# A complete hand-synchronised kernel for one attention-plus-MoE sandwich layer: QKV prologue, attention rounds and expert chunks interleaved across five engines

A Trainium2 kernel in raw Bass, reviewed for correctness before it was run.

## The reference

~~~python
import numpy as np
import jax
import jax.numpy as jnp
def _softmax(x, axis=-1):
    return jax.nn.softmax(x, axis=axis)
def _gelu(x):
    return jax.nn.gelu(x, approximate=True)
def _silu(x):
    return jax.nn.silu(x)
def _sigmoid(x):
    return jax.nn.sigmoid(x)
def _layernorm(x, axis=-1, eps=1e-05):
    m = jnp.mean(x, axis=axis, keepdims=True)
    v = jnp.var(x, axis=axis, keepdims=True)
    return (x - m) / jnp.sqrt(v + eps)
def _scatter_add(tgt, idx, src, axis=0):
    return tgt.at[idx].add(src)
def _segment_sum(src, seg, n):
    return jax.ops.segment_sum(src, seg, n)
kernel_name = 'mk_sandwich_d1_jaxref_r8_2fe901'
def setup_inputs(seed: int=0):
    np.random.seed(seed)
    _w = jnp.asarray
    def _L0_attn_setup():
        import jax, jax.numpy as jnp
        import numpy as np
        DIM = 128
        HEADS = 16
        HEAD_DIM = DIM // HEADS
        THRESH = 0.29514
        SHARP = 15.0
        LN_EPS = 1e-05
        NORM_EPS = 1e-12
        def _l2norm(t):
            n = jnp.sqrt(jnp.sum(t * t, axis=-1, keepdims=True))
            return t / jnp.maximum(n, NORM_EPS)
        key = jax.random.key(seed)
        ks = jax.random.split(key, 8)
        s = 1.0 / np.sqrt(DIM)
        sg = 1.0 / np.sqrt(HEAD_DIM)
        return {'x': jax.random.normal(ks[0], (2, 256, DIM), dtype=jnp.float32), 'Wq': jax.random.uniform(ks[1], (DIM, DIM), jnp.float32, -s, s), 'Wk': jax.random.uniform(ks[2], (DIM, DIM), jnp.float32, -s, s), 'Wv': jax.random.uniform(ks[3], (DIM, DIM), jnp.float32, -s, s), 'gq': jax.random.uniform(ks[4], (HEAD_DIM,), jnp.float32, -sg, sg), 'gk': jax.random.uniform(ks[5], (HEAD_DIM,), jnp.float32, -sg, sg), 'Wo': jax.random.uniform(ks[6], (DIM, DIM), jnp.float32, -s, s), 'bo': jax.random.uniform(ks[7], (DIM,), jnp.float32, -s, s), 'ln_w': jnp.ones((DIM,), jnp.float32), 'ln_b': jnp.zeros((DIM,), jnp.float32)}
    _L0_attn_in = _L0_attn_setup()
    def _L0_ffn_setup():
        import jax, jax.numpy as jnp
        import numpy as np
        B, S, D, F, E, K = (4, 256, 128, 512, 8, 2)
        FS = 128
        LN_EPS = 1e-05
        def _swiglu(x, gu_w, dn_w):
            gate, up = jnp.split(x @ gu_w, 2, axis=-1)
            gate = jnp.clip(gate, -10.0, 10.0)
            return jax.nn.silu(gate) * up @ dn_w
        key = jax.random.key(seed)
        ks = jax.random.split(key, 6)
        s = 0.02
        return {'x': jax.random.normal(ks[0], (B, S, D), jnp.float32), 'ln_gamma': jnp.ones((D,), jnp.float32), 'ln_beta': jnp.zeros((D,), jnp.float32), 'router_w': jax.random.normal(ks[1], (D, E), jnp.float32) * s, 'gate_up_w': jax.random.normal(ks[2], (E, D, 2 * F), jnp.float32) * s, 'down_w': jax.random.normal(ks[3], (E, F, D), jnp.float32) * s, 'shared_gate_up_w': jax.random.normal(ks[4], (D, 2 * FS), jnp.float32) * s, 'shared_down_w': jax.random.normal(ks[5], (FS, D), jnp.float32) * s}
    _L0_ffn_in = _L0_ffn_setup()
    _d = {'L0_attn_x': _L0_attn_in['x'], 'L0_attn_Wq': _L0_attn_in['Wq'], 'L0_attn_Wk': _L0_attn_in['Wk'], 'L0_attn_Wv': _L0_attn_in['Wv'], 'L0_attn_gq': _L0_attn_in['gq'], 'L0_attn_gk': _L0_attn_in['gk'], 'L0_attn_Wo': _L0_attn_in['Wo'], 'L0_attn_bo': _L0_attn_in['bo'], 'L0_attn_ln_w': _L0_attn_in['ln_w'], 'L0_attn_ln_b': _L0_attn_in['ln_b'], 'L0_ffn_ln_gamma': _L0_ffn_in['ln_gamma'], 'L0_ffn_ln_beta': _L0_ffn_in['ln_beta'], 'L0_ffn_router_w': _L0_ffn_in['router_w'], 'L0_ffn_gate_up_w': _L0_ffn_in['gate_up_w'], 'L0_ffn_down_w': _L0_ffn_in['down_w'], 'L0_ffn_shared_gate_up_w': _L0_ffn_in['shared_gate_up_w'], 'L0_ffn_shared_down_w': _L0_ffn_in['shared_down_w']}
    _x0 = _d['L0_attn_x']
    _d['L0_attn_x'] = jax.random.normal(jax.random.fold_in(jax.random.key(seed), 1), (1, 2048, 128), dtype=_x0.dtype)
    del _x0
    return _d
def reference(L0_attn_x, L0_attn_Wq, L0_attn_Wk, L0_attn_Wv, L0_attn_gq, L0_attn_gk, L0_attn_Wo, L0_attn_bo, L0_attn_ln_w, L0_attn_ln_b, L0_ffn_ln_gamma, L0_ffn_ln_beta, L0_ffn_router_w, L0_ffn_gate_up_w, L0_ffn_down_w, L0_ffn_shared_gate_up_w, L0_ffn_shared_down_w):
    def _L0_attn_ref(x, Wq, Wk, Wv, gq, gk, Wo, bo, ln_w, ln_b):
        import jax, jax.numpy as jnp
        import numpy as np
        DIM = 128
        HEADS = 16
        HEAD_DIM = DIM // HEADS
        THRESH = 0.29514
        SHARP = 15.0
        LN_EPS = 1e-05
        NORM_EPS = 1e-12
        def _l2norm(t):
            n = jnp.sqrt(jnp.sum(t * t, axis=-1, keepdims=True))
            return t / jnp.maximum(n, NORM_EPS)
        B, T, D = x.shape
        mu = jnp.mean(x, axis=-1, keepdims=True)
        var = jnp.mean((x - mu) ** 2, axis=-1, keepdims=True)
        x_norm = (x - mu) / jnp.sqrt(var + LN_EPS) * ln_w + ln_b
        def split_heads(t):
            return t.reshape(B, T, HEADS, HEAD_DIM).transpose(0, 2, 1, 3)
        q = _l2norm(split_heads(x_norm @ Wq))
        k = _l2norm(split_heads(x_norm @ Wk))
        v = split_heads(x @ Wv)
        align = jnp.einsum('bhtd,bhsd->bhts', q, k)
        resonance = jax.nn.sigmoid((align - THRESH) * SHARP)
        gate_q = jnp.einsum('bhtd,d->bht', q, gq)
        gate_k = jnp.einsum('bhsd,d->bhs', k, gk)
        modulation = resonance * gate_q[..., :, None] * gate_k[..., None, :]
        collapse = jnp.einsum('bhts,bhsd->bhtd', modulation, v)
        collapse = collapse.transpose(0, 2, 1, 3).reshape(B, T, D)
        return collapse @ Wo + bo
    def _L0_ffn_ref(x, ln_gamma, ln_beta, router_w, gate_up_w, down_w, shared_gate_up_w, shared_down_w):
        import jax, jax.numpy as jnp
        import numpy as np
        B, S, D, F, E, K = (4, 256, 128, 512, 8, 2)
        FS = 128
        LN_EPS = 1e-05
        def _swiglu(x, gu_w, dn_w):
            gate, up = jnp.split(x @ gu_w, 2, axis=-1)
            gate = jnp.clip(gate, -10.0, 10.0)
            return jax.nn.silu(gate) * up @ dn_w
        b, s, d = x.shape
        xf = x.reshape(-1, d)
        mu = jnp.mean(xf, axis=-1, keepdims=True)
        var = jnp.var(xf, axis=-1, keepdims=True)
        xn = (xf - mu) * jax.lax.rsqrt(var + LN_EPS) * ln_gamma + ln_beta
        logits = xn @ router_w
        probs = jax.nn.softmax(logits, axis=-1)
        topv, topi = jax.lax.top_k(probs, K)
        topv = topv / jnp.sum(topv, axis=-1, keepdims=True)
        comb = jnp.sum(jax.nn.one_hot(topi, E, dtype=xn.dtype) * topv[..., None], axis=1)
        out = jnp.zeros_like(xf)
        for e in range(E):
            out = out + comb[:, e:e + 1] * _swiglu(xn, gate_up_w[e], down_w[e])
        out = out + _swiglu(xn, shared_gate_up_w, shared_down_w)
        return out.reshape(b, s, d)
    x = L0_attn_x
    x = x + _layernorm(_L0_attn_ref(_layernorm(x, axis=-1), L0_attn_Wq, L0_attn_Wk, L0_attn_Wv, L0_attn_gq, L0_attn_gk, L0_attn_Wo, L0_attn_bo, L0_attn_ln_w, L0_attn_ln_b), axis=-1)
    x = x + _layernorm(_L0_ffn_ref(_layernorm(x, axis=-1), L0_ffn_ln_gamma, L0_ffn_ln_beta, L0_ffn_router_w, L0_ffn_gate_up_w, L0_ffn_down_w, L0_ffn_shared_gate_up_w, L0_ffn_shared_down_w), axis=-1)
    return x
_drawn_inputs = setup_inputs
def setup_inputs(seed=0):
    import zlib
    import numpy as np
    out = dict(_drawn_inputs(seed))
    spreads = {'L0_attn_ln_w': (1.0, 0.2),
     'L0_attn_ln_b': (0.0, 0.1),
     'L0_ffn_ln_gamma': (1.0, 0.2),
     'L0_ffn_ln_beta': (0.0, 0.1)}
    factors = {}
    for name, (base, spread) in spreads.items():
        noise = np.random.default_rng([zlib.crc32(name.encode()), seed]).standard_normal(out[name].shape)
        drawn = base * np.exp(spread * noise) if base else spread * noise
        out[name] = jnp.asarray(drawn.astype(out[name].dtype))
    for name, factor in factors.items():
        out[name] = (out[name] * factor).astype(out[name].dtype)
    return out
~~~

## The kernel

A first version; none has passed the check yet.

The kernel computes QKV once per 512-token block, then runs 64 attention rounds per block. The feed-forward work of the previous block is folded into those rounds. Queries and keys are split into fp16 high and low parts, and the experts' gate and up weights into two float32r parts, so fast matmul formats keep close to fp32 accuracy. The routing weights of the two chosen experts come from a sigmoid of the logit difference, and all ordering uses monotone semaphores with counts computed from the loop index.

~~~python
from contextlib import ExitStack
import concourse.bass as bass
from concourse import mybir
P = 128
T = 2048
D = 128
H = 16
HD = D // H
SLOTS = 4
G = 4
NG = H // G
TB = 512
SUB = TB // P
NB = T // TB
ST = T // P
E = 8
F = 512
FC = F // P
NCH = E * FC + 1
GU = E * 2 * F + 2 * P
ROUNDS = NG * ST
SPL = 1024
NSPL = -(-GU // SPL)
THRESH, SHARP, EPS, NORM_EPS = 0.29514, 15.0, 1e-5, 1e-12
QK_SCALE = 64.0
RSQRT_MAGIC = 1597463007.0
F32 = mybir.dt.float32
F32R = mybir.dt.float32r
F16 = mybir.dt.float16
BF16 = mybir.dt.bfloat16
I32 = mybir.dt.int32
U32 = mybir.dt.uint32
ALU = mybir.AluOpType
ACT = mybir.ActivationFunctionType
AX_X = mybir.AxisListType.X
C_ID, C_MA, C_MB, C_IO = 0, P, 2 * P, 3 * P
V_LNW, V_LNB, V_GAM, V_BET, V_GQ, V_GK, V_BO = 0, 1, 2, 3, 4, 5, 5 + HD
NCONST, NVEC = 3 * P + E, 5 + HD + D
PRO_STEPS = 53
BLK_STEPS = 105
COMB_CHUNK = 1
def chunk_round(c):
    return 7 + int(c * 1.6)
COMB_ROUND = chunk_round(COMB_CHUNK)
def build(nc, x, wqkv, vecs, consts, ident16, wo, router, gu, down, out):
    ctx = ExitStack()
    with ctx:
        def sb(name, shape, dt=F32):
            return ctx.enter_context(nc.sbuf_tensor(name, shape, dt))
        def sem(name):
            return ctx.enter_context(nc.semaphore(name))
        x_sb = sb("x_sb", [P, ST, D])
        const_sb = sb("const_sb", [P, NCONST])
        vec_sb = sb("vec_sb", [P, NVEC])
        id16 = sb("id16", [P, P], F16)
        w_qkv = sb("w_qkv", [P, 3 * D])
        wo_sb = sb("wo_sb", [P, NG, D])
        rw_sb = sb("rw_sb", [P, E])
        lnb_all = sb("lnb_all", [P, P])
        b_qk = sb("b_qk", [P, 2 * D])
        gu_hi = sb("gu_hi", [P, GU], F32R)
        gu_lo = sb("gu_lo", [P, GU], F32R)
        down_sb = sb("down_sb", [P, NCH, D])
        vg = sb("vg", [P, ST, H, HD])
        kT = sb("kT", [P, NG, T], F16)
        qT = sb("qT", [P, NG, TB], F16)
        q_pad = sb("q_pad", [P, NG, G, TB], F16)
        res = sb("res", [P, 2, G, TB])
        coll = sb("coll", [P, NG, TB])
        gate_q = sb("gate_q", [P, TB])
        gq_parts = sb("gq_parts", [P, 8])
        gq16 = sb("gq16", [P, 3], BF16)
        gm_a = sb("gm_a", [P, P], BF16)
        gm_b = sb("gm_b", [P, P], BF16)
        gm_t = sb("gm_t", [P, P])
        sig_bias = sb("sig_bias", [P, 1])
        tok = sb("tok", [P, SUB, D])
        xn_hi = sb("xn_hi", [P, TB], F32R)
        xn_lo = sb("xn_lo", [P, TB], F32R)
        comb_all = sb("comb_all", [P, 2, TB])
        bst = sb("bst", [P, SUB, 6])
        mv = sb("mv", [P, SUB, 2])
        small = sb("small", [P, 8, SUB])
        logit = sb("logit", [P, SUB, E])
        top = sb("top", [P, SUB, 8])
        topi = sb("topi", [P, SUB, 8], U32)
        topf = sb("topf", [P, SUB, 2])
        pause = sb("pause", [P, 1])
        tdiff = sb("tdiff", [P, SUB])
        twt = sb("twt", [P, 2, SUB])
        hot = sb("hot", [P, 3, SUB, E])
        work = sb("work", [P, 12 * TB])
        gate_c = [work[:, n * TB:(n + 1) * TB] for n in (0, 1)]
        prod = [work[:, n * TB:(n + 1) * TB] for n in (2, 3)]
        sg = [work[:, n * TB:(n + 1) * TB] for n in (4, 5)]
        hid = [work[:, n * TB:(n + 1) * TB] for n in (6, 7)]
        x1 = work[:, 8 * TB:9 * TB].rearrange("p (s d) -> p s d", s=SUB)
        acc = work[:, 9 * TB:10 * TB]
        tmp = work[:, 10 * TB:11 * TB]
        xnT = work[:, 11 * TB:12 * TB]
        combT = tmp[0:E, :]
        raw_w = [work[:, n * SPL:(n + 1) * SPL] for n in (0, 1)]
        hT = work[:, 0:TB]
        raw = work[:, TB:4 * TB].rearrange("p (s n) -> p s n", s=SUB)
        qk = work[:, 4 * TB:6 * TB].rearrange("p (w n) -> p w n", w=2)
        sq = work[:, 6 * TB:8 * TB].rearrange("p (n d) -> p n d", d=HD)
        split = work[:, 8 * TB:12 * TB].bitcast(F16).rearrange(
            "p (w n s d) -> p w n s d", w=2, s=SLOTS, d=HD)
        ssq = sb("ssq", [P, 2, SUB * H])
        rn = sb("rn", [P, 2 * SUB * H])
        rn_t = sb("rn_t", [P, 2 * SUB * H])
        gk_s = sb("gk_s", [P, SUB * H])
        q_dram = nc.dram_tensor("q_dram", (NB, P, NG, TB), F16).ap()
        comb_dram = nc.dram_tensor("comb_dram", (E, TB), F32).ap()
        S = ctx.enter_context(nc.psum_tensor("S", [P, G, TB], F32))
        AV = ctx.enter_context(nc.psum_tensor("AV", [P, TB], F32))
        GB = ctx.enter_context(nc.psum_tensor("GB", [P, TB], F32))
        UB = ctx.enter_context(nc.psum_tensor("UB", [P, TB], F32))
        OB = ctx.enter_context(nc.psum_tensor("OB", [P, TB], F32))
        ident = const_sb[:, C_ID:C_ID + P]
        iota = const_sb[:, C_IO:C_IO + E]
        def col(n):
            return vec_sb[:, n:n + 1]
        in_x = sem("in_x")
        in_w = sem("in_w")
        in_down = sem("in_down")
        in_raw = [sem("in_raw0"), sem("in_raw1")]
        zeroed = sem("zeroed")
        setup = sem("setup")
        bias_mm = sem("bias_mm")
        pro = sem("pro")
        h_ready = sem("h_ready")
        hT_mm = sem("hT_mm")
        hT_ready = sem("hT_ready")
        qkv_mm = sem("qkv_mm")
        raw_ready = sem("raw_ready")
        qk_ready = sem("qk_ready")
        sq_ready = sem("sq_ready")
        unit_ready = sem("unit_ready")
        hi_ready = sem("hi_ready")
        lo_ready = sem("lo_ready")
        vg_ready = sem("vg_ready")
        qk_tr = sem("qk_tr")
        qk_copied = sem("qk_copied")
        q_saved = sem("q_saved")
        q_staged = [sem(f"q_staged{g}") for g in range(NG)]
        w_hi = sem("w_hi")
        w_lo = sem("w_lo")
        score_mm = sem("score_mm")
        sig_done = sem("sig_done")
        av_mm = sem("av_mm")
        gateb_mm = sem("gateb_mm")
        gateb_copied = sem("gateb_copied")
        coll_ready = sem("coll_ready")
        proj_mm = sem("proj_mm")
        blk = sem("blk")
        n2_ready = sem("n2_ready")
        n2_mm = sem("n2_mm")
        xn_ready = sem("xn_ready")
        router_mm = sem("router_mm")
        diff_ready = sem("diff_ready")
        twt_ready = sem("twt_ready")
        comb_ready = sem("comb_ready")
        combT_mm = sem("combT_mm")
        combT_ready = sem("combT_ready")
        comb_saved = sem("comb_saved")
        comb_in = [sem("comb_in0"), sem("comb_in1")]
        gate_mm = sem("gate_mm")
        up_mm = sem("up_mm")
        gate_clipped = sem("gate_clipped")
        prod_ready = sem("prod_ready")
        sg_ready = sem("sg_ready")
        hid_ready = sem("hid_ready")
        down_mm = sem("down_mm")
        acc_ready = sem("acc_ready")
        fin_mm = sem("fin_mm")
        fin_read = sem("fin_read")
        out_ready = sem("out_ready")
        out_saved = sem("out_saved")
        def rsqrt(link, v, y, t):
            link(nc.vector.tensor_scalar(t.bitcast(I32), v.bitcast(I32), 1, None, ALU.logical_shift_right))
            link(nc.vector.tensor_scalar(y.bitcast(I32), t.bitcast(I32), -1.0, RSQRT_MAGIC, ALU.mult, ALU.add))
            for _ in range(3):
                link(nc.vector.scalar_tensor_tensor(out=t, in0=y, scalar=-0.5, in1=y, op0=ALU.mult, op1=ALU.mult))
                link(nc.vector.tensor_tensor(t, t, v, ALU.mult))
                link(nc.vector.scalar_tensor_tensor(out=y, in0=t, scalar=1.5, in1=y, op0=ALU.add, op1=ALU.mult))
        class Steps:
            def __init__(self, eng, s, base):
                self.eng, self.s, self.base, self.n = eng, s, base, 0
            def count(self, ins):
                self.n += 1
                ins.then_inc(self.s, 1)
            def __call__(self, ins, alone=False):
                self.count(ins)
                self.eng.wait_ge(self.s, self.base + self.n)
                if alone:
                    self.eng.memset(pause[:], 0.0)
        def wait(eng, s, value):
            if not isinstance(value, int) or value > 0:
                eng.wait_ge(s, value)
        block = ctx.enter_context(nc.Block())
        @block.sync
        def _(sp):
            for j in range(NB):
                sp.dma_start(x_sb[:, j * SUB:(j + 1) * SUB, :], x[:, j * SUB:(j + 1) * SUB, :]).then_inc(in_x, 16)
            for dst, src in ((const_sb, consts), (vec_sb, vecs), (id16, ident16), (w_qkv, wqkv),
                             (wo_sb, wo), (rw_sb, router)):
                sp.dma_start(dst[:], src).then_inc(in_w, 16)
            sp.dma_start(down_sb[:], down).then_inc(in_down, 16)
            with sp.Fori(0, NB) as i:
                sp.wait_ge(qk_copied, i * 4 + 2)
                sp.dma_start(q_dram[bass.ds(i, 1)].rearrange("o p g t -> (o p) g t"), qT[:]).then_inc(q_saved, 16)
            sp.wait_ge(q_saved, 16 * NB)
            sp.wait_ge(qk_copied, 4 * NB)
            sp.wait_ge(vg_ready, NB)
            for n in range(NSPL):
                w = min(SPL, GU - n * SPL)
                if n >= 2:
                    sp.wait_ge(w_lo, n - 1)
                sp.dma_start(raw_w[n % 2][:, 0:w], gu[:, n * SPL:n * SPL + w]).then_inc(in_raw[n % 2], 16)
            def experts(i):
                sp.wait_ge(combT_ready, i)
                sp.dma_start(comb_dram, combT).then_inc(comb_saved, 16)
                sp.wait_ge(comb_saved, i * 16)
                for e in range(E):
                    if e >= 2:
                        sp.wait_ge(acc_ready, (i - 1) * (E + 1) + e - 1)
                    sp.dma_start(comb_all[:, e % 2, :], comb_dram[e, :].partition_broadcast(P)).then_inc(comb_in[e % 2], 16)
                sp.wait_ge(out_ready, i)
                sp.dma_start(out[:, bass.ds((i - 1) * SUB, SUB), :], tok[:]).then_inc(out_saved, 16)
            with sp.Fori(1, NB) as i:
                experts(i)
            experts(NB)
            sp.wait_ge(out_saved, 16 * NB)
            for g in range(NG):
                sp.wait_ge(q_staged[g], (NB + 1) * 5 * 16)
        @block.gpsimd
        def _(pool):
            nc.gpsimd.memset(q_pad[:].rearrange("p g j t -> p (g j t)").bitcast(F32), 0.0).then_inc(zeroed, 1)
            for n in range(NSPL):
                a, w = n * SPL, min(SPL, GU - n * SPL)
                pool.wait_ge(in_raw[n % 2], 16 * (n // 2 + 1))
                nc.gpsimd.tensor_scalar(gu_hi[:, a:a + w], raw_w[n % 2][:, 0:w], 1.0, 0.0, ALU.mult, ALU.add).then_inc(w_hi, 1)
                pool.wait_ge(w_hi, n + 1)
                nc.gpsimd.tensor_tensor(gu_lo[:, a:a + w], raw_w[n % 2][:, 0:w], gu_hi[:, a:a + w].bitcast(F32),
                                        ALU.subtract).then_inc(w_lo, 1)
            def experts(i):
                for c in range(NCH):
                    n = (i - 1) * NCH + c
                    pool.wait_ge(prod_ready, n + 1)
                    pool.wait_ge(sg_ready, n + 1)
                    wait(pool, down_mm, n - 1 if c >= 2 or not isinstance(i, int) or i > 1 else 0) if c >= 2 else (
                        pool.wait_ge(down_mm, (i - 1) * NCH))
                    nc.gpsimd.tensor_tensor(hid[c % 2], prod[c % 2], sg[c % 2], ALU.mult).then_inc(hid_ready, 1)
            with pool.Fori(1, NB) as i:
                experts(i)
            experts(NB)
        @block.scalar
        def _(act):
            with act.Fori(0, NB) as i:
                act.wait_ge(hT_mm, i + 1)
                nc.scalar.activation(hT, UB[:], ACT.Copy).then_inc(hT_ready, 1)
                for j in range(SUB):
                    act.wait_ge(qkv_mm, i * SUB + j + 1)
                    nc.scalar.activation(raw[:, j, :], (GB, OB)[j % 2][:, 0:3 * D], ACT.Copy).then_inc(raw_ready, 1)
                act.wait_ge(qk_ready, i * SUB + SUB)
                nc.scalar.activation(sq, qk.rearrange("p w n -> p (w n)").rearrange("p (n d) -> p n d", d=HD),
                                     ACT.Square).then_inc(sq_ready, 1)
                act.wait_ge(unit_ready, i + 1)
                for w, slots in ((0, slice(0, 3, 2)), (1, slice(0, 2))):
                    for part in (0, 1):
                        s = slots.start + part * (slots.step or 1)
                        nc.scalar.activation(split[:, w, :, s, :], qk[:, w, :].rearrange("p (n d) -> p n d", d=HD),
                                             ACT.Copy).then_inc(hi_ready, 1)
                for b in range(4):
                    dst = qT[:] if b < 2 else kT[:, :, bass.ds(i * TB, TB)]
                    g = 2 * (b % 2)
                    if b == 0:
                        act.wait_ge(q_saved, i * 16)
                    act.wait_ge(qk_tr, i * 4 + b + 1)
                    nc.scalar.activation(dst[:, g:g + 2, :], (UB, OB)[b % 2][:].bitcast(F16).rearrange("p (g t) -> p g t", g=2),
                                         ACT.Copy).then_inc(qk_copied, 1)
            act.wait_ge(q_saved, 16 * NB)
            act.wait_ge(zeroed, 1)
            def stage(b, g):
                src = q_dram[bass.ds(b, 1)].rearrange("o p g t -> (o p) g t") if not isinstance(b, int) else q_dram[b]
                for j in range(G):
                    r = slice(32 * j, 32 * j + 32)
                    act.dma_start(q_pad[r, g, j, :], src[r, g, :]).then_inc(q_staged[g], 16)
                act.dma_start(qT[:, g, :], src[:, g, :]).then_inc(q_staged[g], 16)
            for g in range(NG):
                stage(0, g)
            def silu(i, c):
                n = (i - 1) * NCH + c
                act.wait_ge(gate_clipped, n + 1)
                if c >= 2:
                    act.wait_ge(hid_ready, n - 1)
                nc.scalar.activation(sg[c % 2], gate_c[c % 2], ACT.Sigmoid).then_inc(sg_ready, 1)
            def top_weights(i):
                act.wait_ge(diff_ready, i)
                nc.scalar.activation(twt[:, 0, :], tdiff[:], ACT.Sigmoid, scale=-1.0).then_inc(twt_ready, 1)
                nc.scalar.activation(twt[:, 1, :], tdiff[:], ACT.Sigmoid).then_inc(twt_ready, 1)
            def rounds(i, experts):
                for k in range(ROUNDS):
                    for half in (0, 1):
                        act.wait_ge(score_mm, i * 2 * ROUNDS + 2 * k + half + 1)
                        if half == 0:
                            wait(act, av_mm, i * ROUNDS + k - 1)
                        nc.scalar.activation(
                            res[:, k % 2, 2 * half:2 * half + 2, :].rearrange("p h t -> p (h t)"),
                            S[:, 2 * half:2 * half + 2, :].rearrange("p h t -> p (h t)"), ACT.Sigmoid,
                            bias=sig_bias[:, 0:1], scale=SHARP / (QK_SCALE * QK_SCALE)).then_inc(sig_done, 1)
                    g, s = k // ST, k % ST
                    if s == 10:
                        act.wait_ge(gateb_mm, i * NG + g + 1)
                        wait(act, coll_ready, i * NG + g)
                        nc.scalar.activation(gate_q[:], GB[:], ACT.Copy, scale=1.0 / QK_SCALE).then_inc(gateb_copied, 1)
                    if s == 1 and g > 0:
                        act.wait_ge(score_mm, i * 2 * ROUNDS + 2 * g * ST)
                        act.wait_ge(gateb_mm, i * NG + g)
                        stage((i + 1) % NB, g - 1)
                    if experts:
                        if k == 7:
                            top_weights(i)
                        for c in range(NCH):
                            if chunk_round(c) == k:
                                silu(i, c)
                act.wait_ge(gateb_mm, i * NG + NG)
                stage((i + 1) % NB, NG - 1)
            act.wait_ge(setup, 1)
            rounds(0, False)
            with act.Fori(1, NB) as i:
                rounds(i, True)
            top_weights(NB)
            for c in range(NCH):
                silu(NB, c)
        @block.tensor
        def _(pe):
            pe.wait_ge(in_w, 6 * 16)
            pe.wait_ge(setup, 3)
            nc.tensor.matmul(GB[:, 0:2 * D], lnb_all[:], w_qkv[:, 0:2 * D], start=True, stop=True).then_inc(bias_mm, 1)
            pe.wait_ge(setup, 5)
            with pe.Fori(0, NB) as i:
                pe.wait_ge(h_ready, i * SUB + SUB)
                pe.wait_ge(qk_copied, i * 4)
                for j in range(SUB):
                    mm = nc.tensor.transpose(UB[:, j * P:(j + 1) * P], tok[:, j, :], ident)
                mm.then_inc(hT_mm, 1)
                pe.wait_ge(hT_ready, i + 1)
                for j in range(SUB):
                    if j >= 2:
                        pe.wait_ge(raw_ready, i * SUB + j - 1)
                    nc.tensor.matmul((GB, OB)[j % 2][:, 0:3 * D], hT[:, j * P:(j + 1) * P], w_qkv[:],
                                     start=True, stop=True).then_inc(qkv_mm, 1)
                pe.wait_ge(raw_ready, i * SUB + SUB)
                pe.wait_ge(hi_ready, i * 4 + 4)
                for b in range(4):
                    pe.wait_ge(lo_ready, i * 2 + b // 2 + 1)
                    if b >= 2:
                        pe.wait_ge(qk_copied, i * 4 + b - 1)
                    bank = (UB, OB)[b % 2][:].bitcast(F16)
                    for gg in (0, 1):
                        for j in range(SUB):
                            n = j * H + (2 * (b % 2) + gg) * G
                            mm = nc.tensor.transpose(
                                bank[:, gg * TB + j * P:gg * TB + (j + 1) * P],
                                split[:, b // 2, n:n + G, :, :].rearrange("p n s d -> p (n s d)"), id16[:])
                    mm.then_inc(qk_tr, 1)
            pe.wait_ge(qk_copied, 4 * NB)
            pe.wait_ge(vg_ready, NB)
            pe.wait_ge(in_down, 16)
            def scores(i, k):
                g, s = k // ST, k % ST
                if s == 0:
                    pe.wait_ge(q_staged[g], (i + 1) * 5 * 16)
                for j in range(G):
                    if j % 2 == 0:
                        wait(pe, sig_done, i * 2 * ROUNDS + 2 * k + j // 2 - 1)
                    mm = nc.tensor.matmul(S[:, j, :], kT[:, g, s * P:(s + 1) * P], q_pad[:, g, j, :], start=True, stop=True)
                    if j % 2 == 1:
                        mm.then_inc(score_mm, 1)
            def values(i, k):
                g, s = k // ST, k % ST
                if s == 0:
                    wait(pe, coll_ready, i * NG + g)
                for j in range(G):
                    if j % 2 == 0:
                        pe.wait_ge(sig_done, i * 2 * ROUNDS + 2 * k + j // 2 + 1)
                    mm = nc.tensor.matmul(AV[32 * j:32 * j + HD, :], vg[:, s, G * g + j, :], res[:, k % 2, j, :],
                                          start=s == 0, stop=s == ST - 1)
                mm.then_inc(av_mm, 1)
            def gate_rows(i, g, before):
                pe.wait_ge(*before)
                nc.tensor.matmul(GB[:], gm_a[:], qT[:, g, :], start=True, stop=False)
                nc.tensor.matmul(GB[:], gm_b[:], qT[:, g, :], start=False, stop=True).then_inc(gateb_mm, 1)
            def project(i):
                pe.wait_ge(coll_ready, i * NG)
                pe.wait_ge(gateb_copied, i * NG)
                for j in range(SUB):
                    for g in range(NG):
                        mm = nc.tensor.matmul(GB[:, j * D:(j + 1) * D], coll[:, g, j * P:(j + 1) * P], wo_sb[:, g, :],
                                              start=g == 0, stop=g == NG - 1)
                mm.then_inc(proj_mm, 1)
            def turn_tokens(i):
                pe.wait_ge(n2_ready, i)
                for j in range(SUB):
                    mm = nc.tensor.transpose(UB[:, j * P:(j + 1) * P], tok[:, j, :], ident)
                mm.then_inc(n2_mm, 1)
            def route(i):
                pe.wait_ge(xn_ready, i * 3)
                for j in range(SUB):
                    mm = nc.tensor.matmul(GB[:, j * E:(j + 1) * E], xnT[:, j * P:(j + 1) * P], rw_sb[:], start=True, stop=True)
                mm.then_inc(router_mm, 1)
            def turn_comb(i, gate_reader):
                pe.wait_ge(comb_ready, i)
                pe.wait_ge(*gate_reader)
                for j in range(SUB):
                    mm = nc.tensor.matmul(GB[0:E, j * P:(j + 1) * P], hot[:, 2, j, :], ident, start=True, stop=True)
                mm.then_inc(combT_mm, 1)
            def three_passes(bank, a):
                for n, (w, v) in enumerate(((gu_hi, xn_hi), (gu_hi, xn_lo), (gu_lo, xn_hi))):
                    mm = nc.tensor.matmul(bank[:], w[:, a:a + P], v[:], start=n == 0, stop=n == 2)
                return mm
            def gate_up(i, c, gate_reader):
                n = (i - 1) * NCH + c
                a, gap = (c // FC * 2 * F + c % FC * P, F) if c < E * FC else (E * 2 * F, P)
                pe.wait_ge(*gate_reader)
                three_passes(GB, a).then_inc(gate_mm, 1)
                if c >= 2:
                    hidden_out(i, c - 2)
                if c == 0:
                    pe.wait_ge(xn_ready, i * 3)
                else:
                    pe.wait_ge(prod_ready, n)
                three_passes(UB, a + gap).then_inc(up_mm, 1)
            def hidden_out(i, c):
                pe.wait_ge(hid_ready, (i - 1) * NCH + c + 1)
                if c % FC == 0:
                    pe.wait_ge(acc_ready, (i - 1) * (E + 1) + c // FC)
                nc.tensor.matmul(OB[:], down_sb[:, c, :], hid[c % 2], start=c % FC == 0,
                                 stop=c % FC == FC - 1 or c == NCH - 1).then_inc(down_mm, 1)
            def turn_out(i):
                pe.wait_ge(acc_ready, i * (E + 1))
                for j in range(SUB):
                    mm = nc.tensor.transpose(UB[:, j * P:(j + 1) * P], acc[:, j * P:(j + 1) * P], ident)
                mm.then_inc(fin_mm, 1)
            def extras(i, k, attention):
                g, s = k // ST, k % ST
                if k == 0:
                    project(i)
                if k == 4:
                    turn_tokens(i)
                if k == 5:
                    route(i)
            def chunk_at(i, k, gate_reader):
                for c in range(NCH):
                    if chunk_round(c) == k:
                        gate_up(i, c, gate_reader)
                        return gate_clipped, (i - 1) * NCH + c + 1
                return gate_reader
            def rounds(i, experts):
                reader = (diff_ready, i) if experts else (qk_copied, 4 * NB)
                for k in range(ROUNDS):
                    scores(i, k)
                    if experts:
                        extras(i, k, True)
                        reader = chunk_at(i, k, reader)
                        if k == COMB_ROUND:
                            turn_comb(i, reader)
                            reader = (combT_ready, i)
                        if k == chunk_round(NCH - 1) + 1:
                            hidden_out(i, NCH - 2)
                        if k == chunk_round(NCH - 1) + 2:
                            hidden_out(i, NCH - 1)
                        if k == ROUNDS - 1:
                            turn_out(i)
                    if k % ST == 9:
                        gate_rows(i, k // ST, reader)
                        reader = (gateb_copied, i * NG + k // ST + 1)
                    if k > 0:
                        values(i, k - 1)
                values(i, ROUNDS - 1)
            pe.wait_ge(setup, 8)
            rounds(0, False)
            pe.wait_ge(w_lo, NSPL)
            with pe.Fori(1, NB) as i:
                rounds(i, True)
            project(NB)
            turn_tokens(NB)
            route(NB)
            reader = (diff_ready, NB)
            for c in range(NCH):
                gate_up(NB, c, reader)
                reader = (gate_clipped, (NB - 1) * NCH + c + 1)
                if c == COMB_CHUNK:
                    turn_comb(NB, reader)
                    reader = (combT_ready, NB)
            hidden_out(NB, NCH - 2)
            hidden_out(NB, NCH - 1)
            turn_out(NB)
        @block.vector
        def _(dve):
            v = nc.vector
            v.memset(sig_bias[:], -SHARP * THRESH).then_inc(setup, 1)
            v.memset(AV[:], 0.0).then_inc(setup, 1)
            dve.wait_ge(in_w, 6 * 16)
            v.tensor_copy(lnb_all[:], col(V_LNB).to_broadcast([P, P])).then_inc(setup, 1)
            dve.wait_ge(bias_mm, 1)
            v.tensor_copy(b_qk[:], GB[:, 0:2 * D]).then_inc(setup, 1)
            v.tensor_scalar(w_qkv[:, 0:2 * D], w_qkv[:, 0:2 * D], col(V_LNW), None, ALU.mult).then_inc(setup, 1)
            v.tensor_copy(gq16[:, 0:1], col(V_GQ)).then_inc(setup, 1)
            dve.wait_ge(setup, 6)
            setup_n = Steps(dve, pro, 0)
            setup_n(v.tensor_tensor(gq_parts[:, 0:1], col(V_GQ), gq16[:, 0:1], ALU.subtract))
            setup_n(v.tensor_copy(gq16[:, 1:2], gq_parts[:, 0:1]))
            setup_n(v.tensor_tensor(gq_parts[:, 1:2], gq_parts[:, 0:1], gq16[:, 1:2], ALU.subtract))
            setup_n(v.tensor_copy(gq16[:, 2:3], gq_parts[:, 1:2]))
            setup_n(v.tensor_copy(gq_parts[:, 2:5], gq16[:, 0:3]))
            setup_n(v.tensor_scalar(gm_t[:], const_sb[:, C_MA:C_MA + P], gq_parts[:, 2:3], None, ALU.mult))
            v.scalar_tensor_tensor(out=gm_a[:], in0=const_sb[:, C_MB:C_MB + P], scalar=gq_parts[:, 3:4], in1=gm_t[:],
                                   op0=ALU.mult, op1=ALU.add).then_inc(setup, 1)
            v.tensor_scalar(gm_b[:], const_sb[:, C_MA:C_MA + P], gq_parts[:, 4:5], None, ALU.mult).then_inc(setup, 1)
            SETUP = setup_n.n
            dve.wait_ge(in_x, 16 * NB)
            s_var, s_r1, s_r2, s_t, s_v2 = (small[:, n, :] for n in range(5))
            def stats(link, src):
                for j in range(SUB):
                    ins = v.bn_stats(bst[:, j, :], src(j))
                    if j < SUB - 1:
                        link.count(ins)
                    else:
                        link(ins, alone=True)
                for j in range(SUB):
                    ins = v.bn_aggr(mv[:, j, :], bst[:, j, :])
                    if j < SUB - 1:
                        link.count(ins)
                    else:
                        link(ins)
            def twice(link):
                link(v.tensor_scalar(s_var, mv[:, :, 1], EPS, None, ALU.add))
                rsqrt(link, s_var, s_r1, s_t)
                link(v.tensor_tensor(s_t, s_r1, s_r1, ALU.mult))
                link(v.tensor_tensor(s_v2, s_t, mv[:, :, 1], ALU.mult))
                link(v.tensor_scalar(s_v2, s_v2, EPS, None, ALU.add))
                rsqrt(link, s_v2, s_r2, s_t)
            with dve.Fori(0, NB) as i:
                link = Steps(dve, pro, i * PRO_STEPS + SETUP)
                stats(link, lambda j: x_sb[:, bass.ds(i * SUB + j, 1), :].rearrange("p o d -> p (o d)"))
                twice(link)
                dve.wait_ge(hT_mm, i)
                for j in range(SUB):
                    v.tensor_scalar(tok[:, j, :], x_sb[:, bass.ds(i * SUB + j, 1), :].rearrange("p o d -> p (o d)"),
                                    mv[:, j, 0:1], s_r1[:, j:j + 1], ALU.subtract, ALU.mult).then_inc(h_ready, 1)
                for j in range(SUB):
                    dve.wait_ge(raw_ready, i * SUB + j + 1)
                    if j == 0:
                        dve.wait_ge(hi_ready, i * 4)
                    v.scalar_tensor_tensor(
                        out=qk[:, :, j * D:(j + 1) * D], in0=raw[:, j, 0:2 * D].rearrange("p (w n) -> p w n", w=2),
                        scalar=s_r2[:, j:j + 1], in1=b_qk[:].rearrange("p (w n) -> p w n", w=2),
                        op0=ALU.mult, op1=ALU.add).then_inc(qk_ready, 1)
                dve.wait_ge(qk_ready, i * SUB + SUB)
                dve.wait_ge(sq_ready, i + 1)
                ss = ssq[:].rearrange("p w n -> p (w n)")
                link(v.tensor_reduce(ss, sq, AX_X, ALU.add))
                link(v.tensor_scalar(ss, ss, NORM_EPS * NORM_EPS, None, ALU.max))
                rsqrt(link, ss, rn[:], rn_t[:])
                link(v.tensor_scalar(rn[:], rn[:], QK_SCALE, None, ALU.mult))
                both = qk.rearrange("p w n -> p (w n)").rearrange("p (n d) -> p n d", d=HD)
                v.tensor_tensor(both, both, rn[:].unsqueeze(2).to_broadcast([P, 2 * SUB * H, HD]), ALU.mult).then_inc(unit_ready, 1)
                dve.wait_ge(unit_ready, i + 1)
                unit_k = qk[:, 1, :].rearrange("p (n d) -> p n d", d=HD)
                unit_q = qk[:, 0, :].rearrange("p (n d) -> p n d", d=HD)
                gk = vec_sb[:, V_GK:V_GK + HD].unsqueeze(1).to_broadcast([P, SUB * H, HD])
                link(v.tensor_tensor(sq[:, 0:SUB * H, :], unit_k, gk, ALU.mult))
                link(v.tensor_reduce(gk_s[:], sq[:, 0:SUB * H, :], AX_X, ALU.add))
                link(v.tensor_scalar(gk_s[:], gk_s[:], 1.0 / QK_SCALE, None, ALU.mult))
                v.tensor_tensor(vg[:, bass.ds(i * SUB, SUB), :, :],
                                raw[:, :, 2 * D:3 * D].rearrange("p s (h d) -> p s h d", d=HD),
                                gk_s[:].rearrange("p (s h) -> p s h", s=SUB).unsqueeze(3).to_broadcast([P, SUB, H, HD]),
                                ALU.mult).then_inc(vg_ready, 1)
                dve.wait_ge(hi_ready, i * 4 + 4)
                for w, unit, los in ((0, unit_q, (1, 3)), (1, unit_k, (2, 3))):
                    link(v.tensor_tensor(split[:, w, :, los[0], :], unit, split[:, w, :, 0, :], ALU.subtract))
                    v.tensor_copy(split[:, w, :, los[1], :], split[:, w, :, los[0], :]).then_inc(lo_ready, 1)
                assert link.n == PRO_STEPS, link.n
            def collapse(i, g):
                dve.wait_ge(av_mm, i * ROUNDS + (g + 1) * ST)
                dve.wait_ge(gateb_copied, i * NG + g + 1)
                if g == 0:
                    wait(dve, proj_mm, i)
                v.tensor_tensor(coll[:, g, :], AV[:], gate_q[:], ALU.mult).then_inc(coll_ready, 1)
            def attention_out(i, link):
                wait(dve, out_saved, (i - 1) * 16)
                dve.wait_ge(proj_mm, i)
                bo = vec_sb[:, V_BO:V_BO + D].unsqueeze(1).to_broadcast([P, SUB, D])
                link(v.tensor_tensor(tok[:], GB[:].rearrange("p (s d) -> p s d", s=SUB), bo, ALU.add))
                stats(link, lambda j: tok[:, j, :])
                link(v.tensor_scalar(s_var, mv[:, :, 1], EPS, None, ALU.add))
                rsqrt(link, s_var, s_r1, s_t)
                for j in range(SUB):
                    link(v.tensor_scalar(tok[:, j, :], tok[:, j, :], mv[:, j, 0:1], s_r1[:, j:j + 1], ALU.subtract, ALU.mult))
                link(v.tensor_tensor(x1, tok[:], x_sb[:, bass.ds((i - 1) * SUB, SUB), :], ALU.add))
                stats(link, lambda j: x1[:, j, :])
                twice(link)
                link(v.tensor_tensor(s_r1, s_r1, s_r2, ALU.mult))
                for j in range(SUB):
                    ins = v.tensor_scalar(tok[:, j, :], x1[:, j, :], mv[:, j, 0:1], s_r1[:, j:j + 1], ALU.subtract, ALU.mult)
                    if j < SUB - 1:
                        link(ins)
                    else:
                        ins.then_inc(n2_ready, 1)
            def expert_in(i):
                dve.wait_ge(n2_mm, i)
                v.tensor_scalar(xnT, UB[:], col(V_GAM), col(V_BET), ALU.mult, ALU.add).then_inc(xn_ready, 1)
                dve.wait_ge(xn_ready, i * 3 - 2)
                v.tensor_copy(xn_hi[:], xnT).then_inc(xn_ready, 1)
                dve.wait_ge(xn_ready, i * 3 - 1)
                v.tensor_tensor(xn_lo[:], xnT, xn_hi[:].bitcast(F32), ALU.subtract).then_inc(xn_ready, 1)
            def choose(i, link):
                dve.wait_ge(router_mm, i)
                link(v.tensor_copy(logit[:], GB[:, 0:SUB * E].rearrange("p (s e) -> p s e", s=SUB)), alone=True)
                for j in range(SUB):
                    ins = v.max(top[:, j, :], logit[:, j, :])
                    if j < SUB - 1:
                        link.count(ins)
                    else:
                        link(ins)
                v.tensor_tensor(tdiff[:], top[:, :, 1], top[:, :, 0], ALU.subtract).then_inc(diff_ready, 1)
                for j in range(SUB):
                    ins = v.max_index(topi[:, j, :], top[:, j, :], logit[:, j, :])
                    if j < SUB - 1:
                        link.count(ins)
                    else:
                        link(ins)
                link(v.tensor_copy(topf[:], topi[:, :, 0:2]))
                for n in (0, 1):
                    link(v.tensor_tensor(hot[:, n], iota.unsqueeze(1).to_broadcast([P, SUB, E]),
                                         topf[:, :, n:n + 1].to_broadcast([P, SUB, E]), ALU.is_equal))
            def combine(i, link):
                dve.wait_ge(twt_ready, i * 2)
                for n in (0, 1):
                    link(v.tensor_tensor(hot[:, n], hot[:, n], twt[:, n, :].unsqueeze(2).to_broadcast([P, SUB, E]), ALU.mult))
                v.tensor_tensor(hot[:, 2], hot[:, 0], hot[:, 1], ALU.add).then_inc(comb_ready, 1)
            def keep_comb(i):
                dve.wait_ge(combT_mm, i)
                v.tensor_copy(combT, GB[0:E, :]).then_inc(combT_ready, 1)
            def hidden(i, c):
                n = (i - 1) * NCH + c
                dve.wait_ge(gate_mm, n + 1)
                if c >= 2:
                    dve.wait_ge(sg_ready, n - 1)
                v.tensor_scalar(gate_c[c % 2], GB[:], 10.0, -10.0, ALU.min, ALU.max).then_inc(gate_clipped, 1)
                dve.wait_ge(up_mm, n + 1)
                dve.wait_ge(gate_clipped, n + 1)
                if c >= 2:
                    dve.wait_ge(hid_ready, n - 1)
                v.tensor_tensor(prod[c % 2], gate_c[c % 2], UB[:], ALU.mult).then_inc(prod_ready, 1)
            def add_expert(i, e, link):
                n = (i - 1) * (E + 1)
                dve.wait_ge(down_mm, (i - 1) * NCH + min((e + 1) * FC, NCH))
                if e < E:
                    dve.wait_ge(comb_in[e % 2], ((i - 1) * (E // 2) + e // 2 + 1) * 16)
                if e == 0:
                    v.tensor_tensor(acc, OB[:], comb_all[:, 0, :], ALU.mult).then_inc(acc_ready, 1)
                elif e < E:
                    link(v.tensor_tensor(tmp, OB[:], comb_all[:, e % 2, :], ALU.mult))
                    dve.wait_ge(acc_ready, n + e)
                    v.tensor_tensor(acc, acc, tmp, ALU.add).then_inc(acc_ready, 1)
                else:
                    dve.wait_ge(acc_ready, n + e)
                    v.tensor_tensor(acc, acc, OB[:], ALU.add).then_inc(acc_ready, 1)
            def finish(i, link):
                dve.wait_ge(fin_mm, i)
                stats(link, lambda j: UB[:, j * P:(j + 1) * P])
                link(v.tensor_scalar(s_var, mv[:, :, 1], EPS, None, ALU.add))
                rsqrt(link, s_var, s_r1, s_t)
                for j in range(SUB):
                    v.tensor_scalar(tok[:, j, :], UB[:, j * P:(j + 1) * P], mv[:, j, 0:1], s_r1[:, j:j + 1],
                                    ALU.subtract, ALU.mult).then_inc(fin_read, 1)
                dve.wait_ge(fin_read, i * SUB)
                v.tensor_tensor(tok[:], tok[:], x1, ALU.add).then_inc(out_ready, 1)
            def rounds(i, experts):
                link = Steps(dve, blk, (i - 1) * BLK_STEPS) if experts else None
                for k in range(ROUNDS):
                    if experts:
                        if k == 0:
                            attention_out(i, link)
                        if k == 5:
                            expert_in(i)
                        if k == 6:
                            choose(i, link)
                            combine(i, link)
                        for c in range(NCH):
                            if chunk_round(c) == k:
                                hidden(i, c)
                                if c == COMB_CHUNK:
                                    keep_comb(i)
                                if c >= 5 and c % FC == 1:
                                    add_expert(i, c // FC - 1, link)
                        if k == chunk_round(NCH - 1) + 1:
                            add_expert(i, E - 1, link)
                        if k == chunk_round(NCH - 1) + 2:
                            add_expert(i, E, link)
                    if k % ST == 0 and k > 0:
                        collapse(i, k // ST - 1)
                collapse(i, NG - 1)
                if experts:
                    finish(i, link)
                    assert link.n == BLK_STEPS, link.n
            rounds(0, False)
            with dve.Fori(1, NB) as i:
                rounds(i, True)
            link = Steps(dve, blk, (NB - 1) * BLK_STEPS)
            attention_out(NB, link)
            expert_in(NB)
            choose(NB, link)
            combine(NB, link)
            for c in range(NCH):
                hidden(NB, c)
                if c == COMB_CHUNK:
                    keep_comb(NB)
                if c >= 5 and c % FC == 1:
                    add_expert(NB, c // FC - 1, link)
            add_expert(NB, E - 1, link)
            add_expert(NB, E, link)
            finish(NB, link)
def _layout(inputs):
    import numpy as np
    a = {k[3:]: np.asarray(v) for k, v in inputs.items()}
    f = np.float32
    rows = np.arange(P)
    same_head = rows[:, None] // 32 == rows[None, :] // 32
    first = (rows[:, None] % 32) < 16
    consts = np.concatenate([np.eye(P), same_head & first, same_head & ~first,
                             np.broadcast_to(np.arange(E), (P, E))], axis=1).astype(f)
    gq = np.tile(a["attn_gq"], P // HD)[:, None]
    gk = np.broadcast_to(a["attn_gk"], (P, HD))
    bo = np.broadcast_to(a["attn_bo"], (P, D))
    vecs = np.concatenate([a["attn_ln_w"][:, None], a["attn_ln_b"][:, None], a["ffn_ln_gamma"][:, None],
                           a["ffn_ln_beta"][:, None], gq, gk, bo], axis=1)
    wo = np.zeros((G, 32, NG, D), f)
    wo[:, :HD] = a["attn_Wo"].reshape(NG, G, HD, D).transpose(1, 2, 0, 3)
    gu = np.concatenate([a["ffn_gate_up_w"].transpose(1, 0, 2).reshape(D, E * 2 * F), a["ffn_shared_gate_up_w"]], axis=1)
    down = np.concatenate([a["ffn_down_w"].reshape(E * FC, P, D), a["ffn_shared_down_w"][None]]).transpose(1, 0, 2)
    return {
        "x": a["attn_x"].reshape(ST, P, D).transpose(1, 0, 2),
        "wqkv": np.concatenate([a["attn_Wq"], a["attn_Wk"], a["attn_Wv"]], axis=1),
        "vecs": vecs, "consts": consts, "ident16": np.eye(P, dtype=np.float16),
        "wo": wo.reshape(P, NG, D), "router": a["ffn_router_w"], "gu": gu, "down": down,
    }
def kernel(**inputs):
    import numpy as _np
    import concourse.bacc as _bacc
    from concourse import mybir as _mybir
    from concourse.bass_utils import run_bass_kernel_spmd as _run
    nc = _bacc.Bacc("TRN2", target_bir_lowering=False, num_devices=1)
    arrays, args = {}, []
    for name, a in _layout(inputs).items():
        a = _np.ascontiguousarray(a)
        arrays[f"in_{name}"] = a
        args.append(nc.dram_tensor(f"in_{name}", a.shape, _mybir.dt.from_np(a.dtype), kind="ExternalInput").ap())
    args.append(nc.dram_tensor("out_0", (P, ST, D), _mybir.dt.float32, kind="ExternalOutput").ap())
    build(nc, *args)
    r = _run(nc, [arrays], core_ids=[0])
    got = r.results[0]["out_0"]
    return got.transpose(1, 0, 2).reshape(1, T, D)
~~~

## The check

The check is the build for the chip, then a run in the instruction-level simulator with its race detector on. The run must end, and the outputs must be finite and agree with the reference within bounds. The ways it can end:

A. it passes
B. a data race: two accesses to the same memory (SBUF, PSUM or DRAM) that nothing orders, a PSUM bank conflict among them
C. a semaphore race: a wait that different increments can meet, or an increment or clear that is not ordered with a wait and can change what the wait sees
D. deadlock or hang: instructions wait on each other for ever, whether the build finds the cycle, the simulator stops, or the run times out
E. NaN or inf turns up in an output or on the way
F. wrong values: finite, but they differ from the reference by more than the check allows
G. a read of memory that was never written or still holds another tile's data, or an access out of bounds
H. the build refuses the kernel: no space, an operand or instruction that the hardware rules do not allow, or a check of the builder such as low-precision accumulation
I. the chip stops the program with an error

## The review, before the run

**Space.** The SBUF tensors sum to about 210,700 bytes per partition. The Trainium skill's page "SBUF — State Buffer" leaves about 208 KiB (212,992) usable, so this fits with roughly 2 KiB spare. PSUM is exactly eight banks: four in `S`, plus `AV`, `GB`, `UB` and `OB`.

**Step counts.** The prologue has 8 statistics steps, 26 in `twice`, 14 for the norm, 3 for the key gate and 2 low parts. That is 53, equal to `PRO_STEPS`. A block has 64 in `attention_out`, 12 in `choose`, 2 in `combine`, 7 in `add_expert` and 20 in `finish`. That is 105, equal to `BLK_STEPS`.

**Score and value rounds.** Bank pair j waits for `2 * k + j // 2 - 1` sigmoids, which is that pair's previous reader. `res[k % 2]` waits for `av_mm` at `k - 1`, so round k-2 has been consumed. `values` at `s == 0` waits for the previous `collapse`.

**AV.** Each head writes rows 32j to 32j+7 with `start=s == 0`. The Trainium skill's page "PSUM — Partial Sum Buffer" says the clear covers a bank times the written quadrants, so the four groups do not disturb each other. Rows 8 to 31 hold the `memset` zero.

**GB, the most shared bank.** The chain is project, bias add, route, `diff_ready`, chunks 0 and 1, `turn_comb`, `combT_ready`, `gate_rows`, `gateb_copied`, chunk 2. Every PE write waits on the previous reader through `reader`. At k=57 `gate_rows` waits for chunk 31's clip, and at k=58 chunk 32 waits for ACT's copy. That copy needs only the scores already issued in round 58.

**UB and OB.** Each up projection after chunk 0 waits `prod_ready`, and chunk 0 waits `xn_ready`. Each expert's first down matmul waits `acc_ready` at `(i - 1) * (E + 1) + c // FC`. Chunk 32 waits for eight additions, and expert 7 waits for 32 down matmuls, so there is no cycle.

**Deadlock around k=16, 32, 48.** DVE runs chunk 6, 16 or 26 before `collapse`. PE issues that chunk before `values(k - 1)`, and blocks on `coll_ready` only one round later. `combine` needs ACT's k=7 sigmoids, whose scores PE issues before chunk 0's wait.

**Scratch reuse in `work`.** `raw_w` covers `hT` and `raw`; SP waits for `q_saved`, `qk_copied` and `vg_ready` first. `gate_c` and `prod` cover `raw_w`; PE waits `w_lo` at `NSPL` before any expert matmul. `combT` lies inside `tmp`; expert 1 overwrites it only after `comb_in[1]`, which SP issues after `comb_saved`.

**DMA semaphores.** `in_x`, `in_w` and `q_staged` are waited on only at full totals. `comb_in` and `in_raw` have one semaphore per slot. The staging total is five stages of 80, which matches `(NB + 1) * 5 * 16`.

**Same-engine hazards.** DVE read-after-write pairs carry a wait. The `pause` memset has no semaphore, but the wait of a later step, which counts a later DVE instruction, covers it before the next `pause` memset. `raw` is refilled after the `vg` read through later DVE work, `h_ready` and `hT_mm`, which relies on in-order completion on DVE.

**Layout and numerics.** Query slots are hi, lo, hi, lo and key slots hi, hi, lo, lo, so all four products appear. `gm_a` and `gm_b` apply three bf16 parts of `gq` to hi plus lo. The two factors of 64 leave through `SHARP / (QK_SCALE * QK_SCALE)` and two `1.0 / QK_SCALE`. The double norm uses var·r1², and the inner bias is taken before `w_qkv` is scaled. Three Newton steps bring the rsqrt to fp32 level. A near-tie between second and third logit could flip an expert, but router matmuls are fp32.

**Least trusted place.** The builder's acceptance of unusual forms: a bf16 stationary operand with an fp16 moving one in `gate_rows`, the 8-row output at partition 96, and `(i + 1) % NB` on a loop register. The Trainium skill's page "TensorE: Matmul & The Clock Gate" allows output starts at 0/32/64/96, which closes the second. The other two have no line against them.

A 0.64, B 0.08, C 0.03, D 0.04, E 0.02, F 0.07, G 0.02, H 0.09, I 0.01

Forecast: A

## The result

The version passed the check.

## Why

No earlier try and no run with a part left out is shown. The account below rests on the code, on counting, and on one passing run.

**Order inside a round.** In rounds 10, 26, 42 and 58, PE has a chunk to issue (c = 2, 12, 22, 32). Its `reader` is then `(gateb_copied, i * NG + k // ST + 1)`, set after `gate_rows` one round earlier. ACT makes that copy at `if s == 10`, after the sigmoids of the same round.

- PE runs `scores(i, k)` before `chunk_at(i, k, reader)`, so the sigmoids can finish. With the two swapped, PE would wait for the copy while ACT waited for the scores: a hang.
- ACT places the copy before `silu(i, c)`. With that order reversed, ACT would wait for a clip whose matmul waits for the copy. Neither swap was run.

**GB from one block to the next.** `project(i)` waits for `coll_ready` at `i * NG` and `gateb_copied` at `i * NG`. GB's last reader in an expert block is not ACT's gate copy but DVE's clip of chunk 32 in round 58. It is covered because `collapse(i, NG - 1)` follows it in DVE's order. It is also covered earlier in PE's own order: `hidden_out(i, NCH - 1)` waits for `hid_ready` of chunk 32, which follows that clip through `gate_clipped`.

**The routing hand-off.** DVE's `combine` in round 6 waits for ACT's sigmoids of round 7. ACT needs `scores(i, 7)`, which PE issues before chunk 0, and chunk 0 waits for `diff_ready` and `xn_ready`. DVE has raised both earlier, in `choose` and `expert_in`, so the chain closes.

**Two buffers in flight.** Bank pair j//2 of `S` waits for `2 * k + j // 2 - 1`: half 0 of round k-1 brings the count to 2k-1 and half 1 to 2k. `res[k % 2]` waits for k-1 value rounds, so round k-2 has been read. One less in the `S` wait would admit a write beside a pending read. The `res` wait is also backed by PE's order, since `values(i, k - 2)` is issued before `scores(i, k)`, whose count ACT waits for.

**`combT` inside `tmp`.** After `keep_comb`, expert 1 is the next to write `tmp` in a block. Its multiply waits for `comb_in[1]`, and SP issues that load only after `sp.wait_ge(comb_saved, i * 16)`. Thus the store of `combT` has finished.

**Loads of `comb_all`.** For e >= 2, SP waits for `(i - 1) * (E + 1) + e - 1` additions, so expert e-2 has left its slot. In the next block, `out_ready` stands between the last addition and the first load.

**Counts.** The prologue gives 53 steps and a block 105, and both are asserted when the kernel is built. Each group is staged once at the start and four times in rounds: 5 × 80 matches `(NB + 1) * 5 * 16`.

**Numbers.** Query slots hi, lo, hi, lo meet key slots hi, hi, lo, lo, so all four products enter the score. `three_passes` leaves out only lo times lo. The bias of the inner attention norm is computed before `w_qkv` is scaled, because DVE waits for `bias_mm`.

**Not settled.** The pass gives no error margin. It does not show how near a second and third router logit came to a tie, nor which precision splits are needed. It also does not tell needed waits from spare ones.

## On a chip

The pass leaves open how a chip rounds the float32r passes and the bf16-by-fp16 matmuls of `gate_rows`, and how closely its Sigmoid follows the simulator's. It also leaves open whether the orderings that rest on one engine finishing its own instructions in turn hold under real timing. This rests on the code alone; no chip run is shown.

## The review in hindsight

The forecast was right. What carried it was the walk through GB's readers and through the rounds where streams meet: chunk 32 against ACT's copy in round 58, chunks 6, 16 and 26 against `collapse`, and `combine` against round 7. Each was closed by program order on a named engine.

One step claimed too much: "Every PE write waits on the previous reader through `reader`." `project` and `route` take no such argument. `project` waits for `coll_ready` and `gateb_copied`, while, after an expert block, the reader it must follow is the clip of chunk 32. The conclusion holds through DVE's order, since the last `collapse` comes after that clip, but the review did not show it.

The round 58 argument also stands for rounds 10, 26 and 42, and depends on ACT copying before `silu`; the review gave only the first half of that order.

The two doubts left with "no line against them", the bf16 and fp16 operands in `gate_rows` and `(i + 1) % NB` on a loop register, were accepted by the build. That was honestly marked as open, and 0.09 on H was a fair price.

## What to carry to other kernels

Where several engines interleave work round by round, list for every round the waits of each engine in code order, and look hardest at rounds where a copy and the next user of its bank fall together. For a shared PSUM bank, name the actual last reader before each write and find what orders it, even when the wait names another event. Where waits use a fixed step count per loop trip, an assert on that count at build time catches a slip in the count before any run.
